# A change to a kernel

A Trainium2 kernel in raw Bass. Each change is traced through the code before it is run; then its result is given, and at the end why.

## The inputs

From the reference program:

~~~python
kernel_name = 'mk_flamingo_gated_d2_seqx_r4_a7a548'
~~~

The reference program's inputs, by name, type and shape:

~~~text
x: float32 [16, 256, 256]
ctx_1024: float32 [16, 256, 256]
g_xattn: float32 [2]
g_ffn: float32 [2]
L0_xattn_igate_w: float32 [8, 768]
L0_xattn_igate_b: float32 [8]
L0_xattn_fgate_w: float32 [8, 768]
L0_xattn_fgate_b: float32 [8]
L0_xattn_ln_scale: float32 [256]
L0_ffn_W_fc: float32 [1024, 256]
L0_ffn_b_fc: float32 [1024]
L0_ffn_A_fc: float32 [16, 256]
L0_ffn_B_fc: float32 [1024, 16]
L0_ffn_W_proj: float32 [256, 1024]
L0_ffn_b_proj: float32 [256]
L0_ffn_A_proj: float32 [16, 1024]
L0_ffn_B_proj: float32 [256, 16]
L1_xattn_Wq: float32 [256, 256]
L1_xattn_Wkv: float32 [256, 512]
L1_xattn_Wc: float32 [256, 256]
L1_ffn_router_w: float32 [256, 8]
L1_ffn_router_b: float32 [8]
L1_ffn_w1: float32 [8, 256, 512]
L1_ffn_b1: float32 [8, 512]
L1_ffn_w2: float32 [8, 512, 256]
L1_ffn_b2: float32 [8, 256]
L1_ffn_sw1: float32 [2, 256, 512]
L1_ffn_sb1: float32 [2, 512]
L1_ffn_sw2: float32 [2, 512, 256]
L1_ffn_sb2: float32 [2, 256]
~~~

## The kernel

This version passes the check below. Parts that the changes do not touch are left out, as marked.

~~~python
from contextlib import ExitStack
import numpy as np
import concourse.bass as bass
from concourse import mybir
from concourse.alu_op_type import AluOpType as ALU
F32 = mybir.dt.float32
F32R = mybir.dt.float32r
BF16 = mybir.dt.bfloat16
ACT = mybir.ActivationFunctionType
AX = mybir.AxisListType
RMAX = bass.bass_isa.ReduceOp.max
P = 128
# ... lines 13 to 49 left out
def pipeline(engine, count, order, parts, head=3, per=2):
    offsets = [offset for _, offset in order]
    loops = (count - max(offsets) - head) // per
    def step(n, u):
        for name, offset in order:
            if name in parts and not (isinstance(n, int) and not 0 <= n + offset < count):
# ... lines 56 to 61 left out
    for n in range(head + per * loops, count - min(offsets)):
        step(n, n % per)
class Mlstm:
    B, S, D, H = 16, 256, 256, 8
# ... lines 66 to 71 left out
        S, D, H, J = Mlstm.S, Mlstm.D, Mlstm.H, Mlstm.J
# ... lines 73 to 113 left out
class LoraWeights:
    LATE = 2
    BANKS = 4
    def __init__(self, nc, ctx, w_fc_t, rank):
# ... lines 118 to 120 left out
        self.R, self.D, self.FF = rank, 256, w_fc_t.shape[2]
        self.KD, self.KF = self.D // P, self.FF // P
        self.G = 2 * rank
        self.WIDE = self.D + self.G
        with ExitStack() as before:
            w1_raw, w2_raw = [before.enter_context(nc.sbuf_tensor(f"b_{name}_raw", shape, F32))
                              for name, shape in (("w1", [P, self.KD, self.FF]), ("w2", [P, self.KF, self.WIDE]))]
        self.w1, self.w2 = sb("w1", [P, self.KD, self.FF]), sb("w2", [P, self.KF, self.WIDE])
# ... lines 129 to 157 left out
    def raise_hi(self, pool, i, done):
        G = self.G
        pool.tensor_scalar(self.up[0:3 * G, self.up_kept[i]], self.up_raw[i], self.inv2[0:3 * G, i:i + 1], None, ALU.mult).then_inc(done, 1)
    def raise_lo(self, dve, i, hi_done, done):
        G = self.G
# ... lines 163 to 186 left out
        B, S, H, J = Mlstm.B, Mlstm.S, Mlstm.H, Mlstm.J
# ... lines 188 to 207 left out
        H, S, LO = Mlstm.H, Mlstm.S, Mlstm.LO
# ... lines 209 to 272 left out
    B, S, H, J = Mlstm.B, Mlstm.S, Mlstm.H, Mlstm.J
# ... lines 274 to 278 left out
        first = FirstInputs(nc, ctx, sem, ctx_in, ctx_t, ln_scale, lora.ln_s, m_dram)
# ... lines 280 to 284 left out
def mlstm_gates(nc, src, x_all, tanh_g, ident, half_neg, ctx_t, gate_w, gate_b, qt_all, rows, lora, first):
    B, S, D, H, J, LO, HALF = Mlstm.B, Mlstm.S, Mlstm.D, Mlstm.H, Mlstm.J, Mlstm.LO, Mlstm.HALF
# ... lines 287 to 290 left out
    R, G = lora.R, lora.G
# ... lines 292 to 565 left out
    B, S, D, H, DH, J = Mlstm.B, Mlstm.S, Mlstm.D, Mlstm.H, Mlstm.DH, Mlstm.J
# ... lines 567 to 893 left out
    J, S, D, H = 2, 256, 256, 16
# ... lines 895 to 902 left out
        J, S, D = self.J, self.S, self.D
# ... lines 904 to 924 left out
def phase_lora_ffn(nc, x_all, tanh_g, ident, half_neg, passed, lora, attn):
    D, FF, G, WIDE = lora.D, lora.FF, lora.G, lora.WIDE
# ... lines 927 to 935 left out
    with ExitStack() as ctx:
# ... lines 937 to 978 left out
        S = attn.S
# ... lines 980 to 1103 left out
        def _(dve):
# ... lines 1105 to 1122 left out
            def keep_low2(n, some=range(T)):
                for t in some:
                    dve.wait_ge(sums_done, n * T + t + 1)
                    dve.tensor_copy(low2_rows[:, t, 0:3 * G].rearrange("p (k g) -> p k g", k=3),
                                    y[t][:, D:WIDE].rearrange("p (k g) -> p k g", k=1).broadcast_to([P, 3, G])).then_inc(low2_kept, 1)
# ... lines 1128 to 1247 left out
        def _(pe):
# ... lines 1249 to 1281 left out
            def product(t, m):
                cols = slice(t * P, (t + 1) * P)
                pe.matmul(y[t][:, 0:WIDE], g_hi[:, m, cols], w2[:, m, :], start=(m == 0), stop=False)
                return pe.matmul(y[t][:, 0:WIDE], g_lo[:, m, cols], w2[:, m, :], start=False, stop=(m == KF - 1))
# ... lines 1286 to 1288 left out
                for t in range(T):
                    pe.wait_ge(x_added, n * T + t + 1)
                    for m in range(EARLY):
                        product(t, m)
                transpose_z(n + 1, 1)
                pe.wait_ge(gelu_lo, GR + n * KF + KF)
                for t in range(T):
                    for m in range(EARLY, KF):
                        mm = product(t, m)
                    mm.then_inc(sums_done, 1)
                    if t == 1:
                        lower(n + 1)
            def first_rows():
                pe.wait_ge(a_z_done, attn.J)
                for c in range(KD):
                    for j in range(attn.J):
                        mm = pe.transpose(halves(turned)[:, c, j * P:(j + 1) * P], attn.z[:, j, c * P:(c + 1) * P], ident[:])
                mm.then_inc(a_zt_done, 1)
            def first_keys():
                pe.wait_ge(gelu_hi, CHUNKS * KF - 2)
                pe.wait_ge(w_lo_done, 1)
                pe.wait_ge(ct_lo_done, 1)
                for k in range(2):
                    cols = slice(D + k * P, D + (k + 1) * P)
                    for c in range(KD):
                        mm = three_passes(pe, halves(K_BANK)[:, k, :], (attn.w_hi[:, c, cols], attn.w_lo[:, c, cols]),
                                          (attn.ct_hi[:, c, :], attn.ct_lo[:, c, :]), c == 0, c == 1)
                mm.then_inc(a_k_done, 1)
            def first_queries():
                pe.wait_ge(gelu_hi, CHUNKS * KF - 1)
                pe.wait_ge(w_lo_done, 2)
                pe.wait_ge(a_zt_lo_done, 1)
                for k in range(2):
                    cols = slice(k * P, (k + 1) * P)
                    for c in range(KD):
                        mm = three_passes(pe, halves(Q_BANK)[:, k, :], (attn.w_hi[:, c, cols], attn.w_lo[:, c, cols]),
                                          (azt_hi[:, c, :], azt_lo[:, c, :]), c == 0, c == 1)
                mm.then_inc(a_q_done, 1)
            def outputs_last(n):
                first_rows()
                pe.wait_ge(gelu_lo, GR + n * KF + EARLY)
                for t in range(LAST):
                    pe.wait_ge(x_added, n * T + t + 1)
                    for m in range(EARLY):
                        product(t, m)
                    if t == 0:
                        first_keys()
                first_queries()
                pe.wait_ge(gelu_lo, GR + n * KF + KF)
                for t in range(LAST):
                    for m in range(EARLY, KF):
                        mm = product(t, m)
                    mm.then_inc(sums_done, 1)
                pe.wait_ge(x_added, n * T + T)
                for m in range(KF):
                    mm = product(LAST, m)
                    if m == KF // 2:
                        turn_low2(n, range(LAST))
                mm.then_inc(sums_done, 1)
                close(n, range(LAST))
                turn_low2(n, range(LAST, T))
                close(n + 1, range(LAST, T))
            def turn_low2(n, some=range(T)):
                pe.wait_ge(low2_kept, n * T + some.stop)
                for t in some:
                    mm = pe.transpose(turned[:, t * P:(t + 1) * P], low2_rows[:, t, :], ident[:])
                mm.then_inc(low2_turned, 1)
            def close(n, some=range(T)):
                pe.wait_ge(low2_lo_done, n + 1)
                for t in some:
                    pe.matmul(y[t][:, 0:D], low2[:, t * P:(t + 1) * P], up[:, FF:FF + D], start=False, stop=True,
                              skip_group_check=True).then_inc(y_done, 1)
            pe.sem_inc(low_done, 1)
            hidden_first()
            with pe.Fori(0, CHUNKS - 1) as n:
                outputs(n)
                hidden(n + 1, True)
            outputs_last(CHUNKS - 1)
class RoutedRows:
    TILES = 4
# ... lines 1369 to 1375 stand in the diff
        self.router_w, self.w1_in = router_w, w1_in[self.E, :, 0:self.KD * self.FF].rearrange("p (c f) -> p c f", c=self.KD)
        self.z = sb("z0", [P, self.TILES, self.WIDE], F32)
        self.w1_hi, self.w1_lo = sb("sw1_hi", [P, self.KD, self.FF]), sb("sw1_lo", [P, self.KD, self.FF])
        self.rw = sb("rw", [P, self.KD, 2, self.E])
        self.e_hi = [sb(f"e_hi{u}", [P, self.KD * self.FF]) for u in range(2)]
        self.banks = [ctx.enter_context(nc.psum_tensor(f"d_bank{i}", [P, 512], F32)) for i in range(self.EARLY)]
        self.zt_hi, self.zt_lo = [[self.tokens(u, part) for u in range(2)] for part in range(2)]
    def tokens(self, u, part):
        return self.e_hi[u][:].rearrange("p (k c t) -> p k c t", k=2, c=self.KD)[:, part]
def phase_attention(nc, x_all, ident, half_neg, attn, routed):
    B, S, D, H = 16, 256, 256, 16
    DH = D // H
    J = S // P
    HALF, PARTS, K3, SCALE = attn.HALF, attn.PARTS, attn.K3, attn.SCALE
    PAIRS = H // 2
    K_MAX = K3 + 2
    OSLOT = 32
    QUAD = P // OSLOT
    QUADS = H // QUAD
    R = 3
    CR = 2
    PR = 8
    SB = 3
    LEAD = 10
    Q_PARTS, K_PARTS = attn.Q_PARTS, attn.K_PARTS
    PLACED = 16 * 2 * PARTS
    with ExitStack() as ctx:
        def sb(name, shape, dt=F32):
            return ctx.enter_context(nc.sbuf_tensor("c_" + name, shape, dt))
        sem = cleared_semaphores(nc, ctx, "c_")
        ctx_t, w_hi, w_lo, minus, c_raw, ct_hi, ct_lo, z = attn.ctx_t, attn.w_hi, attn.w_lo, attn.minus, attn.c_raw, attn.ct_hi, attn.ct_lo, attn.z
        stats, mean_var, rstd = sb("stats", [P, J, 6]), sb("mean_var", [P, J, 2]), sb("rstd", [P, J])
        zt_hi, zt_lo = sb("zt_hi", [P, 2, S], F32R), sb("zt_lo", [P, 2, S], F32R)
        q_split, k_split = attn.q_split, attn.k_split
        va = [sb(f"va{i}", [P, J, H, OSLOT]) for i in range(R)]
        qt = [attn.qt0] + [sb(f"qt{i}", [P, PAIRS, S], F32R) for i in range(1, R)]
        kt = [attn.kt0] + [sb(f"kt{i}", [P, PAIRS, S], F32R) for i in range(1, R)]
        mx = [sb(f"mx{i}", [P, J, 2, PAIRS]) for i in range(2)]
        m_tok = sb("m_tok", [P, J, 2, 2, PAIRS], F32R)
        m_row = sb("m_row", [2 * H, S], F32R)
        probs = [sb(f"probs{i}", [P, J, S]) for i in range(PR)]
        ot = sb("ot", [P, QUADS, S])
        rden, y = sb("rden", [P, 2, J, H // 2]), sb("y", [P, J, D])
        yt_hi, yt_lo = sb("yt_hi", [P, 2, S], F32R), sb("yt_lo", [P, 2, S], F32R)
        def pb(name, shape):
            return ctx.enter_context(nc.psum_tensor("c_" + name, shape, F32))
        s_ps = [routed.banks[i][:].rearrange("p (j s) -> p j s", j=J) for i in range(SB)]
        t_ps = [pb(f"t{i}", [P, J, S])[:] for i in range(2)]
        d_zt_ps = [bank.rearrange("p c t -> p (c t)").rearrange("p (c t) -> p c t", c=routed.KD) for bank in (s_ps[2], t_ps[0])]
        def t_bank(n, p, k):
            return (s_ps if n == B - 1 and p % 2 == 1 else t_ps)[k]
        o_ps = pb("o", [P, 2, S])
        misc = [pb(f"misc{i}", [P, 2, S]) for i in range(2)]
        FIRST = attn.FIRST
        LATE = range(B - 3, B - 1)
        def rows(n):
            return z[:, J * (n % FIRST):J * (n % FIRST) + J, :]
        def even_bank(n):
            return misc[n % 2]
        def odd_bank(n):
            return misc[(n + 1) % 2]
        built = sem("built")
        primed, primed_done = sb("primed", [P, 1]), sem("primed_done")
        minus_placed = sem("minus_placed")
        c_loaded = [sem(f"c_loaded{i}") for i in range(CR)]
        ct_hi_done, ct_lo_done = sem("ct_hi_done"), sem("ct_lo_done")
        stats_done, mv_done, var_eps, rstd_done = sem("stats_done"), sem("mv_done"), sem("var_eps"), sem("rstd_done")
        z_done, zt_done, zt_hi_done, zt_lo_done = sem("z_done"), sem("zt_done"), sem("zt_hi_done"), sem("zt_lo_done")
        q_done, q_hi_done, q_lo_done = sem("q_done"), sem("q_hi_done"), sem("q_lo_done")
        k_done, k_hi_done, k_lo_done = sem("k_done"), sem("k_hi_done"), sem("k_lo_done")
        v_done, va_done = sem("v_done"), sem("va_done")
        q_placed = [attn.q_placed] + [sem(f"q_placed{i}") for i in range(1, R)]
        k_placed = [attn.k_placed] + [sem(f"k_placed{i}") for i in range(1, R)]
        m_placed = [sem(f"m_placed{i}") for i in range(R)]
        s_done, max_done, m_hi_done, m_tok_done = sem("s_done"), sem("max_done"), sem("m_hi_done"), sem("m_tok_done")
        m_turned, m_row_done = sem("m_turned"), sem("m_row_done")
        t_done, exp_done, pv_done, ot_done = sem("t_done"), sem("exp_done"), sem("pv_done"), sem("ot_done")
        o_turned, rden_done, y_done, y_turned = sem("o_turned"), sem("rden_done"), sem("y_done"), sem("y_turned")
        yt_hi_done, yt_lo_done = sem("yt_hi_done"), sem("yt_lo_done")
        out_done, x_done = sem("out_done"), sem("x_done")
# ... lines 1456 to 1507 left out
        def _(pool):
# ... lines 1509 to 1530 left out
            for done, count in ((ct_hi_done, 1), (ct_lo_done, 1), (var_eps, FIRST), (rstd_done, FIRST)):
                pool.sem_inc(done, count)
# ... lines 1533 to 1941 left out
def moe_sizes(x_all, router_w, w2_in):
    class S:
        D, E, NE, FF = 256, router_w.shape[2], w2_in.shape[0], w2_in.shape[2] * P
# ... lines 1945 to 1952 left out
        WIDE = RoutedRows.WIDE
        PAIRS = TOP * TILES * P
    return S
class Stage:
    pass
def phase_moe(nc, x_all, tanh_g, ident, half_neg, passed, routed, router_w, router_b, w1_in, b1_in, w2_in, b2_in, out):
    S = moe_sizes(x_all, router_w, w2_in)
    z_rows = nc.dram_tensor("d_z_rows", [(S.E + 1) * S.ROWS, S.WIDE], F32, kind="Internal").ap()
    y_rows = nc.dram_tensor("d_y_rows", [S.PAIRS + S.PAIR_TILES * S.TOK, S.D], F32, kind="Internal").ap()
    zt_kept = nc.dram_tensor("d_zt_kept", [S.CHUNKS, P, 2, S.KD * S.TOK], F32, kind="Internal").ap()
    with ExitStack() as ctx:
        def sb(name, shape, dt=F32):
            return ctx.enter_context(nc.sbuf_tensor("d_" + name, shape, dt))
        sem = cleared_semaphores(nc, ctx, "d_")
        class M:
            prob = sb("prob", [P, S.TILES, S.TOP])
            tile_expert, spare_rows = sb("tile_expert", [P, S.PAIR_TILES]), sb("spare_rows", [P, S.PAIR_TILES, S.T])
            count = sb("count", [P, S.E])
            tiles_at = sb("tiles_at", [1, 2, S.PAIR_TILES], mybir.dt.int32)
            half_tanh = sb("half_tanh", [P, 1])
            b1 = sb("b1", [P, S.NE, S.KF])
            z_in = [sb(f"z_in{u}", [P, S.T, S.WIDE]) for u in range(2)]
            e_raw = [sb(f"e_raw{u}", [P, S.KD * S.FF + S.KF]) for u in range(2)]
            e_hi, e_lo = routed.e_hi, [sb(f"e_lo{u}", [P, S.KD * S.FF], F32R) for u in range(2)]
            e_bias = [sb(f"e_bias{u}", [P, S.KF]) for u in range(2)]
            w2_hi, w2_lo = sb("w2_hi", [P, S.E, S.KF, S.D], F32R), sb("w2_lo", [P, S.E, S.KF, S.D], F32R)
            s1_hi, s1_lo = routed.w1_hi, routed.w1_lo
            s2_hi, s2_lo = sb("s2_hi", [P, S.KF, S.D], F32R), sb("s2_lo", [P, S.KF, S.D], F32R)
            g_full = sb("g_full", [P, S.KF, S.TOK])
            g_hi, g_lo = [sb(f"g_hi{u}", [P, S.KF, S.TOK], F32R) for u in range(2)], [sb(f"g_lo{u}", [P, S.KF, S.TOK], F32R) for u in range(2)]
            banks = routed.banks + [ctx.enter_context(nc.psum_tensor(f"d_bank{i}", [P, 512], F32)) for i in range(routed.EARLY, 8)]
            z_in_loaded = [sem(f"z_in_loaded{u}") for u in range(2)]
            e_loaded = [sem(f"e_loaded{u}") for u in range(2)]
        route = moe_route(nc, S, M, ctx, sem, x_all, tanh_g, ident, half_neg, routed, w1_in, router_b, b1_in, w2_in, z_rows, zt_kept)
        experts = moe_experts(nc, S, M, ctx, sem, route, ident, passed, w1_in, w2_in, b2_in, z_rows, y_rows, zt_kept)
        combine = moe_combine(nc, S, M, sem, route, experts, x_all, tanh_g, zt_kept, y_rows, out)
        block = ctx.enter_context(nc.Block())
        @block.sync
        def _(sync):
            route.sync(sync)
            experts.sync(sync)
            combine.sync(sync)
        @block.gpsimd
        def _(pool):
            route.gpsimd(pool)
            experts.gpsimd(pool)
        @block.scalar
        def _(act):
            route.scalar(act, experts.turn_act)
            experts.scalar(act)
            combine.scalar(act)
        @block.vector
        def _(dve):
            route.vector(dve, experts.turn_dve)
            experts.vector(dve)
            combine.vector(dve)
        @block.tensor
        def _(pe):
            route.tensor(pe, experts.turn_pe)
            experts.tensor(pe)
            combine.tensor(pe)
def moe_route(nc, S, M, ctx, sem_of, x_all, tanh_g, ident, half_neg, routed, w1_in, router_b, b1_in, w2_in, z_rows, zt_kept):
    E, NE, KD, KF, FF, D, T, TOK, TOP = S.E, S.NE, S.KD, S.KF, S.FF, S.D, S.T, S.TOK, S.TOP
    TILES, CHUNKS = S.TILES, S.CHUNKS
    HR, GR = 3, 4
    NR = 4
    ZR = 6
    DIRECT = 3
    GW = 2 * E
    PT = 2 * T
    GT = 4 * T
    GROUPS = TILES // GT
    PER_STEP = GT
    LOADED = ((6, 7), (4, 5), (0, 1), (2, 3))
    LOAD_AT = (1, 3, 5, 7)
    I32 = mybir.dt.int32
    def sb(name, shape, dt=F32):
        return ctx.enter_context(nc.sbuf_tensor("dr_" + name, shape, dt))
    def sem(name):
        return sem_of("r_" + name)
    MID = CHUNKS // 2
    def z_tile(i):
        return z_row(i)[:, 0:D]
    def z_row(i):
        return routed.z[:, i, :] if i < routed.TILES else z[:, i - routed.TILES, :]
    def z_cols(first, count, col):
        tiles = routed.z[:, first:first + count] if first < routed.TILES else z[:, first - routed.TILES:first - routed.TILES + count]
        return tiles[:, :, col:col + 1]
    TURNED_AT = (None, None, 4, 5, 6, 7)
    def tokens_at(u, part):
        if u < 2:
            return routed.tokens(u, part)
        return M.w2_hi[:, TURNED_AT[u], KD * part:KD * part + KD, :]
    def turned_all(engine, u):
        engine.wait_ge(zt_stored[u], 32 * ((CHUNKS - 1 - u) // ZR + 1))
        engine.wait_ge(gates_done, CHUNKS)
    zt_hi, zt_lo = [tokens_at(u, 0) for u in range(ZR)], [tokens_at(u, 1) for u in range(ZR)]
    zt_in = [M.w2_hi[:, 2 + u].rearrange("p m d -> p (m d)").rearrange("p (k c t) -> p k c t", k=2, c=KD) for u in range(2)]
    w1_hi, w1_lo = routed.w1_hi, routed.w1_lo
    rw_both = [routed.rw[:, c].rearrange("p k e -> p (k e)") for c in range(KD)]
    rw_hi = [routed.rw[:, c, 0, :] for c in range(KD)]
    rb = sb("rb", [P, E])
    b1 = M.b1
    expert = sb("expert", [P, E])
    above = sb("above", [P, 2, P], BF16)
    stats = sb("stats", [P, PT, 6])
    mean_var, rstd = [sb(f"mean_var{u}", [P, PT, 2]) for u in range(NR)], [sb(f"rstd{u}", [P, PT]) for u in range(NR)]
    gates, top = sb("gates", [P, GT, E]), sb("top", [P, GT, 8])
    top_i, top_f = sb("top_i", [P, GT, 8], mybir.dt.uint32), sb("top_f", [P, GT, TOP])
    pick = sb("pick", [P, GT, TOP, E])
    both = [sb(f"both{u}", [P, GT + 1, E], BF16) for u in range(2)]
    row, row_k = sb("row", [P, GT, E]), sb("row_k", [P, GT, TOP, E])
    pos_all = sb("pos_all", [P, TILES, TOP])
    pos_i = sb("pos_i", [P, TILES * TOP], I32)
    diff, den = sb("diff", [P, TILES]), sb("den", [P, TILES])
    w2_hi, w2_lo, g_full, g_hi, g_lo = M.s2_hi, M.s2_lo, M.g_full, M.g_hi, M.g_lo
    zeros = sb("zeros", [P, T, S.WIDE])
    tile_no = sb("tile_no", [P, S.PAIR_TILES])
    cnt, tiles, ends = sb("cnt", [P, E]), sb("tiles", [P, E]), sb("ends", [P, E + 1])
    base, base_step = sb("base", [P, E + 1]), sb("base_step", [P, E])
    past = sb("past", [P, E, S.PAIR_TILES])
    tab = sb("tab", [P, 2, S.PAIR_TILES])
    zero1 = sb("zero1", [P, E])
    pad_i = sb("pad_i", [1, E + 1], I32)
    with nc.sbuf_tensor("dr_z", [P, TILES - routed.TILES, S.WIDE], F32) as z:
        w2_raw = z[:, TILES - 2 * PT:TILES - PT, 0:D]
    zt_ps = [M.banks[4 + u][:].rearrange("p (c t) -> p c t", c=KD) for u in range(2)]
    route_ps = [M.banks[i][:].rearrange("p (t e) -> p t e", e=E) for i in (3, 6)]
    def hid_bank(n, m):
        return M.banks[(n * KF + m) % HR] if isinstance(n, int) and n < MID else M.banks[m]
    def y_bank(n, u):
        return M.banks[7 if isinstance(n, int) and n < MID else 6 + u][:].rearrange("p (t d) -> p t d", t=T)
    gates_ps, rank_ps = [bank[:, 0:2 * GT].rearrange("p (t k) e -> p t k e", k=2) for bank in route_ps], [bank[:, 256 // E:] for bank in route_ps]
    small_loaded, shared_loaded, ready = sem("small_loaded"), sem("shared_loaded"), sem("ready")
    pool_ready, act_ready = sem("pool_ready"), sem("act_ready")
    stats_done, mv_done, var_eps, rstd_done = sem("stats_done"), sem("mv_done"), sem("var_eps"), sem("rstd_done")
    z_done, zt_done, zt_hi_done, zt_lo_done = sem("z_done"), sem("zt_done"), sem("zt_hi_done"), sem("zt_lo_done")
    gates_done, both_done, rank_done, pos_done, pos_kept = sem("gates_done"), sem("both_done"), sem("rank_done"), sem("pos_done"), sem("pos_kept")
    route, ranked = sem("route"), sem("ranked")
    hid_done, gelu_hi, gelu_full, gelu_lo = sem("hid_done"), sem("gelu_hi"), sem("gelu_full"), sem("gelu_lo")
    y_done, x_added = sem("y_done"), sem("x_added")
    scattered = [sem(f"scattered{i}") for i in range(2)]
    zt_stored, zt_loaded = [sem(f"zt_stored{u}") for u in range(ZR)], [sem(f"zt_loaded{u}") for u in range(2)]
    weights_loaded = [sem(f"weights_loaded{i}") for i in range(len(LOADED))]
    split_hi, first_hi, split_lo, tables_done = sem("split_hi"), sem("first_hi"), sem("split_lo"), sem("tables_done")
    padded, zeros_set, tokens_set = sem("padded"), sem("zeros_set"), sem("tokens_set")
    diff_done, exp_done, last, pads_done = sem("diff_done"), sem("exp_done"), sem("last"), sem("pads_done")
    SPLITS = {(8, 1): 6, (8, 3): 7, (9, 1): 4, (9, 3): 5, (10, 1): 0, (10, 3): 1}
    FIRST_TILES = {(14, 1): 0, (14, 3): 1}
    ALL_SPLITS = list(SPLITS.values()) + [2, 3]
    def on_sync(sync):
        for dst, src in ((b1[:], b1_in), (rb[:], router_b.partition_broadcast(P))):
            sync.dma_start(dst, src).then_inc(small_loaded, 16)
        sync.dma_start(w2_raw, w2_in[E]).then_inc(shared_loaded, 16)
        def load_expert(group):
            if group == 0:
                sync.wait_ge(ready, 3)
            for e in LOADED[group]:
                sync.dma_start(M.w2_lo[:, e].bitcast(F32), w2_in[e]).then_inc(weights_loaded[group], 16)
        def keep(r):
            sync.wait_ge(zt_lo_done, r + 1)
            for k, part in enumerate((zt_hi, zt_lo)):
                sync.dma_start(zt_kept[r, :, k], part[r % ZR][:].rearrange("p c t -> p (c t)").bitcast(F32)).then_inc(zt_stored[r % ZR], 16)
        def load(n):
            sync.wait_ge(zt_stored[n % ZR], 32 * (n // ZR + 1))
            if n >= DIRECT + 2:
                sync.wait_ge(hid_done, KF * (n - 1))
            sync.dma_start(zt_in[n % 2][:].rearrange("p k c t -> p k (c t)").bitcast(F32), zt_kept[n]).then_inc(zt_loaded[n % 2], 16)
        def clear_rows(some):
            sync.wait_ge(zeros_set, 3)
            sync.wait_ge(pads_done, 2)
            for e in some:
                row = sync.value_load(pad_i[:, e:e + 1], min_val=0, max_val=(E + 1) * S.ROWS - TOK)
                sync.dma_start(z_rows[bass.ds(row, TOK), :].rearrange("(t p) d -> p t d", p=P), zeros[:]).then_inc(padded, 16)
        for r in range(2):
            keep(r)
        for h in range(CHUNKS):
            if 2 * h + 2 < CHUNKS:
                keep(2 * h + 2)
# ... lines 2132 to 2141 stand in the diff
        for u in range(2):
            e = sync.value_load(M.tiles_at[:, 0, u:u + 1], min_val=0, max_val=E - 1)
            sync.dma_start(M.e_raw[u][:], w1_in[bass.ds(e, 1)].rearrange("e p f -> p (e f)")).then_inc(M.e_loaded[u], 16)
        at = [sync.value_load(M.tiles_at[:, 1, u:u + 1], min_val=0, max_val=(E + 1) * S.ROWS - TOK) for u in range(2)]
        sync.wait_ge(padded, 16 * (E + 1))
        for half in range(2):
            sync.wait_ge(scattered[half], 16 * TILES * TOP // 2)
        for u in range(2):
            sync.dma_start(M.z_in[u][:], z_rows[bass.ds(at[u], TOK), :].rearrange("(t p) d -> p t d", p=P)).then_inc(M.z_in_loaded[u], 16)
        for u in range(ZR):
            sync.wait_ge(zt_stored[u], 32 * ((CHUNKS - 1 - u) // ZR + 1))
    def on_gpsimd(pool):
        def rstds(q):
            pool.wait_ge(mv_done, PT * (q + 1))
            pool.tensor_scalar(rstd[q % NR][:], mean_var[q % NR][:, :, 1], LN_EPS, None, ALU.add).then_inc(var_eps, 1)
            pool.wait_ge(var_eps, q + 1)
            pool.tensor_tensor(rstd[q % NR][:], rstd[q % NR][:], half_neg[:, 0:PT], ALU.pow).then_inc(rstd_done, 1)
        def scatter(i):
            group, place = i // GT, i % GT
            if place == 0:
                pool.wait_ge(pos_done, group + 1)
                pool.wait_ge(tokens_set, 3)
            apart = 5 * place // 2 if group == GROUPS - 1 else place
            pool.wait_ge(gelu_hi, KF * (2 * group + 3) + apart if i > 0 else 2 * KF)
            for k in range(TOP):
                at = TOP * i + k
                pool.indirect_dma_start(z_rows, bass.IndirectOffsetOnAxis(ap=pos_i[:, at:at + 1], axis=0), z_row(i),
                                        None).then_inc(scattered[2 * i // TILES], 16)
        pool.sem_inc(var_eps, 1)
        pool.sem_inc(rstd_done, 1)
        pool.memset(above[:], 1.0).then_inc(pool_ready, 1)
        pool.memset(zeros[:, :, 0:D], 0.0).then_inc(zeros_set, 1)
        pool.memset(zeros[:, :, D:D + 1], 2.0 * (S.PAIRS + S.PAIR_TILES * TOK)).then_inc(zeros_set, 1)
        pool.memset(zeros[:, :, D + 1:], -1.0).then_inc(zeros_set, 1)
        pool.iota(M.spare_rows[:], pattern=[[TOK, S.PAIR_TILES], [P, T]], base=S.PAIRS, channel_multiplier=1,
                  allow_small_or_imprecise_dtypes=True).then_inc(tokens_set, 1)
        for first, count in ((0, routed.TILES), (routed.TILES, TILES - routed.TILES)):
            pool.iota(z_cols(first, count, D), pattern=[[2 * P, count], [0, 1]], base=2 * P * first + 1, channel_multiplier=2,
                      allow_small_or_imprecise_dtypes=True).then_inc(tokens_set, 1)
        for u in range(2):
            pool.memset(both[u][:], 0.0)
        rstds(1)
        pool.iota(expert[:], pattern=[[1, E]], base=0, channel_multiplier=0, allow_small_or_imprecise_dtypes=True)
        pool.iota(M.count[:], pattern=[[S.ROWS, E]], base=0, channel_multiplier=0, allow_small_or_imprecise_dtypes=True)
        pool.iota(base[:], pattern=[[S.ROWS, E + 1]], base=0, channel_multiplier=0, allow_small_or_imprecise_dtypes=True)
        pool.iota(tile_no[:], pattern=[[1, S.PAIR_TILES]], base=0, channel_multiplier=0, allow_small_or_imprecise_dtypes=True)
        pool.wait_ge(pool_ready, 1)
        pool.affine_select(out=above[:, 0, :], in_=above[:, 0, :], compare_op=ALU.is_gt, fill=0.0, base=0,
                           pattern=[[1, P]], channel_multiplier=-1).then_inc(pool_ready, 1)
        rstds(2)
        for h in range(CHUNKS):
            if h == 2:
                scatter(0)
            if PT * (h + 3) < TILES:
                rstds(h + 3)
            if h >= 2 and PT * (h - 2) < TILES:
                for i in range(max(1, PT * (h - 2)), PT * (h - 1)):
                    scatter(i)
    def on_scalar(act, turn_experts):
        def turn(r):
            act.wait_ge(zt_done, r + 1)
            after(act, zt_stored[r % ZR], 32 * (r // ZR))
            after(act, gates_done, r - ZR + 1)
            if ZR <= r < ZR + DIRECT:
                act.wait_ge(hid_done, KF * (r - ZR + 1))
            act.activation(zt_hi[r % ZR][:], zt_ps[r % 2][:], ACT.Copy).then_inc(zt_hi_done, 1)
        def hidden(n, m):
            act.wait_ge(hid_done, n * KF + m + 1)
            after(act, gelu_lo, n * KF + m + 1 - GR)
            if m == 0:
                after(act, y_done, n - 1)
            act.activation(g_full[:, m % GR, :], hid_bank(n, m)[:, 0:TOK], ACT.Gelu, bias=b1[:, E, m:m + 1]).then_inc(gelu_full, 1)
            act.activation(g_hi[n % 2][:, m, :], hid_bank(n, m)[:, 0:TOK], ACT.Gelu, bias=b1[:, E, m:m + 1]).then_inc(gelu_hi, 1)
        def split(e):
            group = [e in experts for experts in LOADED].index(True)
            act.wait_ge(weights_loaded[group], 32)
            if e in TURNED_AT:
                turned_all(act, TURNED_AT.index(e))
            if e == 2:
                act.wait_ge(hid_done, (CHUNKS - 1) * KF)
            if e == 3:
                act.wait_ge(hid_done, CHUNKS * KF)
            act.activation(M.w2_hi[:, e], M.w2_lo[:, e].bitcast(F32), ACT.Copy).then_inc(split_hi, 1)
        def split_first(u):
            act.wait_ge(M.e_loaded[u], 16)
            turned_all(act, u)
            act.activation(M.e_bias[u][:], M.e_raw[u][:, KD * FF:KD * FF + KF], ACT.Copy).then_inc(first_hi, 1)
            act.activation(M.e_hi[u][:], M.e_raw[u][:, 0:KD * FF], ACT.Copy).then_inc(first_hi, 1)
        act.sem_inc(zt_hi_done, 2)
        act.wait_ge(small_loaded, 32)
        for m in range(2):
            hidden(0, m)
        act.wait_ge(shared_loaded, 16)
        act.activation(w2_hi[:], w2_raw, ACT.Copy).then_inc(act_ready, 1)
        for h in range(CHUNKS):
            for m in range(KF):
                if m % 2 == 0 and 2 * h + 2 + m // 2 < CHUNKS:
                    turn(2 * h + 2 + m // 2)
                if h >= 1 or m >= 2:
                    hidden(h, m)
                if (h, m) in SPLITS:
                    split(SPLITS[h, m])
                if (h, m) in FIRST_TILES:
                    split_first(FIRST_TILES[h, m])
        split(2)
        act.wait_ge(diff_done, GROUPS)
        act.activation(den[:], diff[:], ACT.Exp).then_inc(exp_done, 1)
        split(3)
        turn_experts(act)
    def on_vector(dve, turn_experts):
        def sums(q, some):
            for t in some:
                dve.bn_stats(stats[:, t, :], x_all[:, PT * q + t, :]).then_inc(stats_done, 1)
        def moments(q):
            for t in range(PT):
                dve.wait_ge(stats_done, PT * q + t + 1)
                dve.bn_aggr(mean_var[q % NR][:, t, :], stats[:, t, :]).then_inc(mv_done, 1)
        def stats_part(q):
            sums(q, range(PT))
            moments(q)
        def norm(q):
            dve.wait_ge(rstd_done, q + 1)
            for t in range(PT):
                dve.tensor_scalar(z_tile(PT * q + t), x_all[:, PT * q + t, :], mean_var[q % NR][:, t, 0:1], rstd[q % NR][:, t:t + 1],
                                  ALU.subtract, ALU.mult).then_inc(z_done, 1)
        def turn(r):
            dve.wait_ge(zt_hi_done, r + 1)
            dve.tensor_tensor(zt_lo[r % ZR][:], zt_ps[r % 2][:], zt_hi[r % ZR][:], ALU.subtract).then_inc(zt_lo_done, 1)
        def hidden(n, m):
            dve.wait_ge(gelu_hi, n * KF + m + 1)
            dve.wait_ge(gelu_full, n * KF + m + 1)
            dve.tensor_tensor(g_lo[n % 2][:, m, :], g_full[:, m % GR, :], g_hi[n % 2][:, m, :], ALU.subtract).then_inc(gelu_lo, 1)
        def output(n):
            dve.wait_ge(y_done, n + 1)
            xs = x_all[:, T * n:T * (n + 1), :]
            dve.scalar_tensor_tensor(out=xs, in0=y_bank(n, n % 2), scalar=M.half_tanh[:, 0:1], in1=xs, op0=ALU.mult, op1=ALU.add).then_inc(x_added, 1)
        step, after_pick = Chain(dve, route, 7), Chain(dve, ranked, 4)
        def choose(g):
            step.begin(g)
            dve.wait_ge(gates_done, GT // T * (g + 1))
            step(dve.tensor_tensor(gates[:], gates_ps[g % 2][:, :, 1, :],
                                   rb[:].rearrange("p (a e) -> p a e", a=1).broadcast_to([P, GT, E]), ALU.add))
            step(dve.tensor_tensor(gates[:], gates_ps[g % 2][:, :, 0, :], gates[:], ALU.add))
            for t in range(GT):
                ins = dve.max(top[:, t, :], gates[:, t, :])
            step(ins)
            for t in range(GT):
                ins = dve.max_index(top_i[:, t, :], top[:, t, :], gates[:, t, :])
            step(ins)
        def mark(g):
            step(dve.tensor_copy(top_f[:], top_i[:, :, 0:TOP]))
            begun = max(0, routed.TILES - GT * g)
            if begun > 0:
                dve.tensor_copy(z_cols(GT * g, begun, D + 1), top_i[:, 0:begun, 0:1])
            step(dve.tensor_copy(z_cols(GT * g + begun, GT - begun, D + 1), top_i[:, begun:, 0:1]))
            dve.tensor_tensor(diff[:, GT * g:GT * (g + 1)], top[:, :, 1:2].rearrange("p t a -> p (t a)"),
                              top[:, :, 0:1].rearrange("p t a -> p (t a)"), ALU.subtract).then_inc(diff_done, 1)
            step(dve.tensor_tensor(pick[:], expert[:].rearrange("p (a b e) -> p a b e", a=1, b=1).broadcast_to([P, GT, TOP, E]),
                                   top_f[:].rearrange("p t (k a) -> p t k a", a=1).broadcast_to([P, GT, TOP, E]), ALU.is_equal))
            after(dve, rank_done, g - 1)
            dve.tensor_tensor(both[g % 2][:, 0:GT, :], pick[:, :, 0, :], pick[:, :, 1, :], ALU.add).then_inc(both_done, 1)
        def rank(g):
            after_pick.begin(g)
            dve.wait_ge(rank_done, g + 1)
            after_pick(dve.tensor_tensor(row[:], rank_ps[g % 2][:, 0:GT, :],
                                         M.count[:].rearrange("p (a e) -> p a e", a=1).broadcast_to([P, GT, E]), ALU.add))
            after_pick(dve.tensor_tensor(M.count[:], M.count[:], rank_ps[g % 2][:, GT, :], ALU.add))
            after_pick(dve.tensor_tensor(row_k[:], pick[:], row[:].rearrange("p t (a e) -> p t a e", a=1).broadcast_to([P, GT, TOP, E]), ALU.mult))
            here = pos_all[:, GT * g:GT * (g + 1), :]
            after_pick(dve.tensor_reduce(here, row_k[:], AX.X, ALU.add))
            dve.tensor_copy(pos_i[:, TOP * GT * g:TOP * GT * (g + 1)], here.rearrange("p t k -> p (t k)")).then_inc(pos_done, 1)
        chain = Chain(dve, last, 48)
        chain.begin(0)
        def count_tiles():
            dve.tensor_copy(pad_i[:, 0:E], M.count[0:1, :]).then_inc(pads_done, 1)
            dve.tensor_copy(pad_i[:, E:E + 1], base[0:1, E:E + 1]).then_inc(pads_done, 1)
            chain(dve.tensor_scalar(cnt[:], expert[:], float(S.ROWS), None, ALU.mult))
            chain(dve.tensor_tensor(cnt[:], M.count[:], cnt[:], ALU.subtract))
            chain(dve.tensor_scalar(tiles[:], cnt[:], 1.0 / TOK, (TOK - 1.0) / TOK - 0.5 + 0.5 / TOK, ALU.mult, ALU.add))
            chain(dve.tensor_scalar(tiles[:], tiles[:], ROUND, ROUND, ALU.add, ALU.subtract))
            chain(dve.tensor_copy(ends[:, 0:1], zero1[:, 0:1]))
            chain(dve.tensor_tensor_scan(ends[:, 1:E + 1], tiles[:], zero1[:], 0.0, ALU.add, ALU.add))
        def mark_tiles():
            for e in range(E):
                ins = dve.tensor_scalar(past[:, e, :], tile_no[:], ends[:, e + 1:e + 2], None, ALU.is_ge)
            chain(ins)
            chain(dve.scalar_tensor_tensor(out=base[:, 0:E], in0=ends[:, 0:E], scalar=-float(TOK), in1=base[:, 0:E], op0=ALU.mult, op1=ALU.add))
            chain(dve.tensor_tensor(base_step[:], base[:, 1:E + 1], base[:, 0:E], ALU.subtract))
            dve.tensor_scalar(tab[:, 1, :], tile_no[:], float(TOK), None, ALU.mult)
        def begin_tables():
            chain(dve.tensor_copy(tab[:, 0, :], past[:, 0, :]))
        def place_tiles(some):
            for e in some:
                if e > 0:
                    dve.tensor_tensor(tab[:, 0, :], tab[:, 0, :], past[:, e, :], ALU.add)
                chain(dve.scalar_tensor_tensor(out=tab[:, 1, :], in0=past[:, e, :], scalar=base_step[:, e:e + 1], in1=tab[:, 1, :],
                                               op0=ALU.mult, op1=ALU.add))
        def write_tables():
            chain(dve.scalar_tensor_tensor(out=past[:, 0, :], in0=tile_no[:], scalar=-float(TOK), in1=past[:, E - 1, :], op0=ALU.mult, op1=ALU.mult))
            chain(dve.tensor_tensor(tab[:, 1, :], tab[:, 1, :], past[:, 0, :], ALU.add))
            chain(dve.tensor_scalar(tab[:, 0, :], tab[:, 0, :], float(E - 1), None, ALU.min))
            chain(dve.tensor_copy(M.tile_expert[:], tab[:, 0, :]))
            dve.tensor_copy(M.tiles_at[:], tab[0:1]).then_inc(tables_done, 1)
        def split(e):
            dve.wait_ge(split_hi, ALL_SPLITS.index(e) + 1)
            dve.tensor_tensor(M.w2_lo[:, e], M.w2_lo[:, e].bitcast(F32), M.w2_hi[:, e], ALU.subtract).then_inc(split_lo, 1)
        def split_first(u):
            dve.wait_ge(first_hi, 2 * (u + 1))
            dve.tensor_tensor(M.e_lo[u][:], M.e_raw[u][:, 0:KD * FF], M.e_hi[u][:], ALU.subtract).then_inc(split_lo, 1)
        def prepare_biases():
            dve.tensor_scalar(M.half_tanh[:], tanh_g[:, 3:4], 1.0 / (NE - E), None, ALU.mult).then_inc(ready, 1)
            dve.memset(zero1[:], 0.0).then_inc(ready, 1)
            dve.wait_ge(pool_ready, 2)
        for done in (stats_done, mv_done, z_done):
            dve.sem_inc(done, PT)
        dve.sem_inc(zt_lo_done, 2)
        sums(1, range(PT))
        moments(1)
        norm(1)
        stats_part(2)
        for m in range(2):
            hidden(0, m)
        dve.wait_ge(act_ready, 1)
        dve.tensor_tensor(w2_lo[:], w2_raw, w2_hi[:], ALU.subtract).then_inc(ready, 1)
        for h in range(CHUNKS):
            for m in range(KF):
                if m == 0 and 2 * h + 2 < CHUNKS:
                    turn(2 * h + 2)
                if m == 2 and 2 * h + 3 < CHUNKS:
                    turn(2 * h + 3)
                if m == 1 and PT * (h + 2) < TILES:
                    norm(h + 2)
                if h >= 1 or m >= 2:
                    hidden(h, m)
                if m == 2 and PT * (h + 3) < TILES:
# ... lines 2377 to 2504 left out
        first = MID + 2
# ... lines 2506 to 2521 left out
def moe_experts(nc, S, M, ctx, sem_of, route, ident, passed, w1_in, w2_in, b2_in, z_rows, y_rows, zt_kept):
    E, KD, KF, FF, D, T, TOK = S.E, S.KD, S.KF, S.FF, S.D, S.T, S.TOK
# ... lines 2524 to 2758 left out
def moe_combine(nc, S, M, sem_of, route, experts, x_all, tanh_g, zt_kept, y_rows, out):
    E, NE, KD, KF, FF, D, T, TOK, TOP = S.E, S.NE, S.KD, S.KF, S.FF, S.D, S.T, S.TOK, S.TOP
# ... lines 2761 to 2996 left out
~~~

## The check

Each version is built for the chip and then run in the instruction-level simulator with its race detector on. The run must end, and the outputs must be finite and agree with the reference within bounds. A version can fail by a data race, a semaphore race, a deadlock, NaN or inf, wrong values, a read of memory that it has not written, or a refusal by the build. The simulator fills memory that was never written with NaN and refuses most reads of bytes that still belong to an earlier tile.

## Change 1, to the kernel above

~~~diff
--- before.py
+++ after.py
@@ -1369,7 +1369,7 @@
     EARLY = 3
     E, KD, FF = 8, 2, 512
     D = 256
-    WIDE = D + 2
+    WIDE = D + 16
     def __init__(self, nc, ctx, router_w, w1_in):
         def sb(name, shape, dt=F32R):
             return ctx.enter_context(nc.sbuf_tensor("d_" + name, shape, dt))
@@ -2132,10 +2132,8 @@
                 keep(2 * h + 3)
             if DIRECT <= h + 2 < CHUNKS:
                 load(h + 2)
-            if h == 9:
-                clear_rows(range(0, E // 2))
-            if h == 10:
-                clear_rows(range(E // 2, E + 1))
+            if 9 <= h < 9 + (E + 2) // 2:
+                clear_rows(range(2 * (h - 9), min(2 * (h - 8), E + 1)))
             if h in LOAD_AT:
                 load_expert(LOAD_AT.index(h))
         sync.wait_ge(tables_done, 1)
~~~

### Trace

1. The hunks.
- Hunk 1: `RoutedRows.WIDE` goes from 258 to 272. It sizes `routed.z`, `dr_z`, `zeros`, `z_in[u]` and the DRAM tensor `z_rows`, and it sets the width of the scatter source `z_row(i)`.
- Hunk 2: `clear_rows` moves from two calls (h = 9, 10) to five (h = 9 to 13). It touches `zeros_set`, `pads_done`, `padded`, `pad_i`, `z_rows` and the order on the sync queue.

2. Sizes. The reference uses B = 16 and S = 256, so there are 4096 tokens, or 32 tiles of 128. `y_bank` views 512 columns as `(t d)` with D = 256, so T = 2 and TOK = 256. That suggests CHUNKS = 16, which fits the key (14, 3) in `FIRST_TILES`. The defining lines, 1945 to 1952, are left out.

3. Hunk 2 by hand, with E = 8. `(E + 2) // 2` is 5, so h runs from 9 to 13.
- h = 9: range(0, 2).
- h = 11: range(4, 6).
- h = 13: range(8, min(10, 9)), which is index 8 alone.
- Indices 0 to 8 each appear once. Nine DMAs of 16 give `padded` = 144, which equals `sync.wait_ge(padded, 16 * (E + 1))`. The count closes.

4. Can the spread calls deadlock? Each call waits for `zeros_set >= 3` and `pads_done >= 2`. The old code made both waits at h = 9 as well, and the first new call meets them at the same point, so later calls find them already met. Between the calls sit `load(11)` to `load(15)`, which wait on `zt_stored` and on `hid_done >= KF * (n - 1)`. The only printed wait on `padded` comes after the loop, so no printed producer of those semaphores depends on a clear. No cycle forms. `pad_i` is written once, in `count_tiles`, ahead of `pads_done`.

5. Do later clears race with readers of `z_rows`? The `z_in` loads follow the wait for 144 and both `scattered` waits. The clears begin at `pad_i`, the final `M.count`, past the rows given to tokens. Their order against the scatters was not set by a semaphore before and the change adds no new pair of that kind.

6. `zeros` at the new width. The memsets cover `0:D`, `D:D + 1` and `D + 1:`. The last is open-ended and now fills columns 257 to 271 with -1.0. The clear DMA reads only written bytes, and its shape [128, 2, 272] matches the `z_rows` view.

7. The scatter source. `z_row(i)` returns `routed.z[:, i, :]` or `z[:, i - routed.TILES, :]`, the full 272 columns. Who writes them?
- Columns 0 to 255: `norm` through `z_tile`, `z_row(i)[:, 0:D]`.
- Column 256: `pool.iota(z_cols(first, count, D), ...)`.
- Column 257: `dve.tensor_copy(z_cols(..., D + 1), top_i[...])` in `mark`.
- `z_cols` returns `tiles[:, :, col:col + 1]`, one column per call.
- Columns 258 to 271: no printed line writes them. At width 258 the three writers covered the row exactly.

8. First trip. At h = 2, `scatter(0)` waits on `pos_done >= 1`, `tokens_set >= 3` and `gelu_hi >= 2 * KF`. It then issues `indirect_dma_start(z_rows, ..., z_row(0), None)`. This reads `d_z0[:, 0, 0:272]`, with 14 columns (56 bytes per partition) that were never written under that name. Middle trip i = 16 reads `dr_z[:, 12, :]` and last trip i = 31 reads `dr_z[:, 27, :]`, with the same gap. The attention phase fills the first tiles of `routed.z` in lines that are left out. For tiles 4 to 31, the printed writers are the ones in step 7, plus the `w2_raw` load, which covers `0:D` only.

9. What do those bytes hold? `d_z0` and `dr_z` are allocated after earlier phases have used and released SBUF tensors. If the bytes still belong to an earlier tensor, the simulator refuses the read. If they were never touched, the scatter still reads memory that the kernel has not written, which fails the check too. Whether `moe_experts` consumes those columns is in left-out lines. The placement cannot be formed from the printed code, but three earlier phases make reuse likely over 32 separate gaps.

10. Space. Each tile row grows by 56 bytes. There are 4 + 28 + 2 + 4 = 38 rows, so 2128 bytes per partition. The total cannot be formed. `dr_z` is released at the end of its `with`, so later tensors may alias it, and the growth shifts that overlap. Those allocations are left out.

11. Weighing. Hunk 2 closes on counts and waits. Hunk 1 widens every scatter source by 14 columns without a writer, and this happens on every schedule from `scatter(0)` onward. A build refusal for space or a shifted alias is possible but not shown. The forecast is a refused read of unwritten or stale bytes at one of the first scatters.

Verdict before the run: it reads memory that it has not written, or goes out of bounds (chance of passing: 20 in 100).

### Result

The version read memory that it had not written, or went out of bounds.

~~~text
RuntimeError: Attempt to read data for sbuf tensor d_z0 (id: 120) accessed memory that's potentially conflicting with
  - b_w1 (line 120, 
~~~

## Trying a fix

Steps 7 to 9 found it. `d_z0` (id 120) is `routed.z`; its unwritten columns 258 to 271 likely still belong to `b_w1`, whose entry is cut after "line 120,". `dr_z` has the same gap. Pool must fill both before the iota increments of `tokens_set`, which `scatter` awaits.

~~~diff
--- before.py
+++ after.py
@@ -2036,7 +2036,7 @@
     def z_row(i):
         return routed.z[:, i, :] if i < routed.TILES else z[:, i - routed.TILES, :]
-    def z_cols(first, count, col):
+    def z_cols(first, count, col, width=1):
         tiles = routed.z[:, first:first + count] if first < routed.TILES else z[:, first - routed.TILES:first - routed.TILES + count]
-        return tiles[:, :, col:col + 1]
+        return tiles[:, :, col:col + width]
     TURNED_AT = (None, None, 4, 5, 6, 7)
     def tokens_at(u, part):
@@ -2175,4 +2175,5 @@
                   allow_small_or_imprecise_dtypes=True).then_inc(tokens_set, 1)
         for first, count in ((0, routed.TILES), (routed.TILES, TILES - routed.TILES)):
+            pool.memset(z_cols(first, count, D + 2, S.WIDE - D - 2), -1.0)
             pool.iota(z_cols(first, count, D), pattern=[[2 * P, count], [0, 1]], base=2 * P * first + 1, channel_multiplier=2,
                       allow_small_or_imprecise_dtypes=True).then_inc(tokens_set, 1)
~~~

Two memsets cover columns 258 to 271 of tiles 0 to 3 and 4 to 31, so every scatter source is written in full. Each precedes an `iota` on the same engine whose increment `scatter` awaits, and `tokens_set` still totals 3. No space is added. The remaining risk is a left-out reader in `moe_experts` that slices `z_in` from D to the end and expects two columns, or a left-out alias of `dr_z`. Passing is likelier than not. Chance of passing: 77 in 100.

The patched version passed the check.

The run confirms that every byte read had a writer in time, with width 272 and the five `clear_rows` calls kept; it was not run on a chip. The patch cures the fault and gives up nothing of the change. "Pool must fill both" is too strong: another engine could write these columns if `scatter` awaited its count. No run tested hunk 2 alone.

## Why change 1 failed

The check refuses most reads of bytes that still belong to an earlier tensor, this scatter's among them, so a DMA that takes a whole row of an SBUF tensor needs a writer for each of its columns under that tensor's name. Before the change the `iota` and `mark` filled the last two of the 258 columns, and `norm` filled the first 256 through `z_tile` for tiles 4 to 31. For tiles 0 to 3 the first 256 are written in left-out lines. No column of a scatter source was then without a writer.

On a chip (not run) stale bytes would be copied into padding columns of `z_rows`; whether `moe_experts` consumes them is in left-out lines.

The trace in hindsight. Step 7 decided it, and step 8 carried it to the first scatter. Two details of steps 4 and 5 are false, and neither changes the forecast. In step 4, `load(11)` is issued at h = 9 ahead of the first clear, so only `load(12)` to `load(15)` sit between the calls. In step 5, the ninth clear begins at `base[0:1, E:E + 1]`, which `count_tiles` copies into the last column of `pad_i`, and not at `M.count`.

The message settles step 9's doubt: the bytes could still belong to an earlier tensor, so the read was refused. The build succeeded, which closes step 10's space doubt. The patched version keeps the new width and the spread clears, so neither the spread clears nor a shifted alias of `dr_z` failed the check; the new width did so only through the columns without a writer.

Step 7's first writer, and with it the claim that three writers covered the row, holds for tiles 4 to 31 only, since the printed calls of `norm` begin at `norm(1)`. Steps 2 and 10 rested on left-out sizes and allocations, step 8 on left-out attention writes, and step 9 on a guess about reuse. Step 5 took it that clears and scatters touch disjoint rows, which the passing run supports in the simulator only.

To carry over. When a constant that sizes a row is enlarged, list every read of the whole row and check that each added column has a writer under that tensor's name before it. Open-ended slices such as `D + 1:` grow with the row, while fixed ones such as `col:col + 1` do not.
